# Attention, then two routed mixture-of-experts layers with a tanh edge term

A Trainium2 kernel in raw Bass, and a series of changes to it. Each change is traced through the code, then its result is given.

The kernel runs attention over `B = 4` batches, then a mixture of `E0 = 8` experts, a tanh edge term, and a second mixture of `E1 = 15` routed experts beside a shared one. The Tensor engine turns and multiplies, the Scalar engine normalises and copies out of PSUM, the Vector engine forms statistics and routes, and GpSimd takes powers for `rs` and issues the indirect gathers and scatters of token rows. Row tiles live in `xs`, `xn` and `edge`, eight tiles handled as four pairs, and the small buffers `ve` and `rs` serve one normalisation after another. Nothing is scheduled automatically: each engine runs its own program, and counted semaphores such as `x2_rstd`, `mix_ready`, `x4_made`, `x4_squared` and `m1.var` order every hand-over. On the Vector engine, `then` also holds the queue until the instruction just issued has finished.

## The inputs

The reference program's inputs, by name, type and shape:

~~~text
x: float32 [4, 256, 256]
ctx_512: float32 [4, 256, 64]
g_xattn: float32 [2]
g_ffn: float32 [2]
L0_xattn_W_k: float32 [64, 64]
L0_xattn_b_k: float32 [64]
L0_xattn_ln_gamma: float32 [256]
L0_xattn_ln_beta: float32 [256]
L0_ffn_router_w: float32 [8, 256]
L0_ffn_gate_w: float32 [8, 688, 256]
L0_ffn_up_w: float32 [8, 688, 256]
L0_ffn_down_w: float32 [8, 256, 688]
L1_xattn_W: float32 [1, 128]
L1_xattn_b: float32 [1]
L1_ffn_gate_w: float32 [15, 256]
L1_ffn_w1: float32 [15, 176, 256]
L1_ffn_w2: float32 [15, 256, 176]
L1_ffn_w3: float32 [15, 176, 256]
L1_ffn_sw1: float32 [176, 256]
L1_ffn_sw2: float32 [256, 176]
L1_ffn_sw3: float32 [176, 256]
~~~

## The kernel

This version passes the check below. Parts that the changes do not touch are left out, as marked.

~~~python
import concourse.bass as bass
from concourse import mybir
from contextlib import ExitStack
P = 128
B, N, H, D = 4, 256, 256, 64
T = B * N
NT = T // P
NS = NT // 2
AT_ONCE = 4
KH = H // P
HALF = P // 2
E0, F0 = 8, 688
E1, F1 = 15, 176
def most_halves(experts):
    return min(experts * (T // HALF), (2 * T + (HALF - 1) * experts) // HALF)
def most_tiles(experts):
    return -(-most_halves(experts) // 2)
S0, S1 = most_tiles(E0), most_tiles(E1)
ONE_LAST = most_halves(E0) < 2 * S0
LATE = S1 + NT - NS
NF0, NF1 = -(-F0 // P), -(-F1 // P)
FC0, FC1 = 120, 96
CH0 = F0 // 2
GU0, GU1 = KH * 2 * F0, KH * 2 * F1
WD0, WD1 = NF0 * H, NF1 * H
GUALL = E0 * GU0
WDALL = E0 * WD0
def second_weights():
    had_gu = had_dn = 0
    for k in range(1, E0):
        gu, dn = min(E1 + 1, k * GU0 // GU1), min(E1 + 1, k * WD0 // WD1)
        if gu > had_gu or dn > had_dn:
            yield k, had_gu, gu, had_dn, dn
        had_gu, had_dn = gu, dn
C_ID = 0
C_LT = C_ID + P
C_SLOT = C_LT + E1 * E1
C_NH = C_SLOT + 2 * S1
C_VAL = C_NH + 1
C_PAD = C_VAL + 2 * NT
C_JUNK = C_PAD + S1
C_ALL = C_JUNK + 1
H_TRI, H_ONE, H_LO, H_ALL = 0, P, 2 * P, 3 * P
RING = 4
M_CTX = 0
M_WK = M_CTX + T
M_WJ = M_WK + P
M_WI = M_WJ + P
M_ALL = M_WI + 1
M_ROWS = 80
V_GAMMA, V_BETA, V_GX, V_GF = 0, N, 2 * N, 2 * N + 2
V_ALL = 2 * N + 4
LN_EPS = 1e-5
SIM_EPS = 1e-6
SIM_SCALE = float(N) ** -0.5
NEVER = -3.0e38
UNITS = 4096.0
def build(nc, x, xt, small, vecs, router, const_f, const_h, gu0, wd0, gu1, wd1, out):
    fp32, fp16, i32, u32 = mybir.dt.float32, mybir.dt.float16, mybir.dt.int32, mybir.dt.uint32
    ALU = mybir.AluOpType
    ACT = mybir.ActivationFunctionType
    X = mybir.AxisListType.X
    rows = nc.dram_tensor("rows", (T, H), fp32).ap()
    results = nc.dram_tensor("results", (2 * T + S1 * P, H), fp32).ap()
    sums = nc.dram_tensor("sums", (T + P, H), fp32).ap()
    sums_t = sums.rearrange("(i p) h -> p i h", p=P)
    rows_t = rows.rearrange("(i p) h -> p i h", p=P)
    results_t = results[0:2 * T, :].rearrange("(i p k) h -> p i (k h)", p=P, k=2)
    x_t = x.rearrange("(i p) h -> p i h", p=P)
    xt_t = xt.rearrange("p (b n) -> p b n", b=B)
    out_t = out.rearrange("(i p) h -> p i h", p=P)
    ctx = ExitStack()
    with ctx:
        def sb(name, shape, dt=fp32):
            return ctx.enter_context(nc.sbuf_tensor(name, shape, dt))
        def sem(name):
            return ctx.enter_context(nc.semaphore(name))
        wgu = sb("wgu", [P, GUALL])
        wdn = sb("wdn", [P, WDALL])
        rows3 = sb("rows3", [P, 3 * NT * H])
        xn, edge, xs = (rows3[:, n * NT * H:(n + 1) * NT * H].rearrange("p (i h) -> p i h", h=H) for n in range(3))
        stage_dn0 = rows3[:, NT * H - WD0:NT * H]
        stage_gu0 = rows3[:, NT * H:NT * H + GU0]
        small_sb = sb("small_sb", [M_ROWS, M_ALL])
        vec_sb = sb("vec_sb", [P, V_ALL])
        router_sb = sb("router_sb", [P, KH, E0 + E1])
        cf = sb("cf", [P, C_ALL])
        ch = sb("ch", [P, H_ALL], fp16)
        neg_mean = sb("neg_mean", [P, B])
        key_sum = sb("key_sum", [P, B])
        floor = sb("floor", [P, NT])
        squares = sb("squares", [P, NT])
        fs = sb("fs", [P, NT])
        tg = sb("tg", [P, 4])
        edge_c = sb("edge_c", [P, 3])
        tanh_sum, edge_shift, edge_mean = (sb(x, [P, NT]) for x in ("tanh_sum", "edge_shift", "edge_mean"))
        z_scale, z_bias = sb("z_scale", [P, NT]), sb("z_bias", [P, NT])
        lower = sb("lower", [P, 2 * T])
        keys = edge.rearrange("d (b q) n -> d b q n", q=2)
        xT_all = xn.rearrange("p (b k) n -> p b k n", k=KH)
        values = lower[:, 0:T].rearrange("p (i d) -> p i d", d=P)
# ... lines 102 to 136 left out
        psum = [ctx.enter_context(nc.psum_tensor(f"bank{i}", [P, 512], fp32)) for i in range(8)]
# ... lines 138 to 155 left out
        shares_ready, shares_turned, shares_done = (
            sem("shares_ready"), sem("shares_turned"), sem("shares_done"))
        x2_var, x2_rstd = sem("x2_var"), sem("x2_rstd")
        mix_ready, mixed = sem("mix_ready"), sem("mixed")
        half_shared, gu_copied, z_copied, z_added, late_added = (
# ... lines 161 to 164 left out
        LARGEST = {"oh": 2 * NT * E1, "w12": 2 * NT * E1, "A": (NT + 1) * E1,
                   "lt": E1 * E1, "scmp": 2 * S1 * (E1 - 1), "owner": 2 * S1, "ownf": 2 * S1, "place": 2 * NT, "c12": 2 * NT, "rest": 2 * NT, "share": S0, "lo": 2 * NT, "hi": 2 * NT,
                   "parts": 3 * NT,
                   "L2": NT * E1, "R2": NT * E1, "top": NT * 8, "which": NT * 8}
        STAY = ("c12", "tok", "dst", "owner", "share", "ends")
# ... lines 170 to 189 left out
        class Mixture:
            def __init__(m, n, experts, tiles, chunks, wide, ahead):
# ... lines 192 to 196 left out
                m.inverse = psum[3][:, 0:tiles]
                m.var, m.rstd, m.xn_ready = sem(f"var{n}"), sem(f"rstd{n}"), sem(f"xn_ready{n}")
                m.xnT_done, m.xnT_copied = sem(f"xnT_done{n}"), sem(f"xnT_copied{n}")
                m.logits_done, m.picked = sem(f"logits_done{n}"), sem(f"picked{n}")
# ... lines 201 to 233 left out
                m.owner = work("owner", 2 * tiles, dt=i32)
        share = work("share", S0)
        last_tile = work("ends", E0, dt=i32)
        rest, parts = work("rest", 2 * NT), work("parts", 3, 2 * NT, dt=fp16)
        split = rows3[:].bitcast(fp16)[:, 0:2 * NT * 3 * S0].rearrange(
            "p (i q s) -> p i q s", q=3, s=S0)
        turned = psum[7][:, 0:3 * S0]
        norms_ready, x4_made, x4_squared, z_terms = (
            sem("norms_ready"), sem("x4_made"), sem("x4_squared"), sem("z_terms"))
        mix = [Mixture(0, E0, S0, NF0, FC0, 1), Mixture(1, E1, S1, NF1, FC1, 2)]
        def steps(step, total):
            for s in range(total):
                step(s, s % RING)
        def weights_of(eng, expert, t):
            if t <= RING:
                eng.wait_ge(w0_order, expert + 1)
            else:
                eng.wait_ge(w0_order, E0)
        def landed(n, r):
            return n * (16 // RING) + (16 - 16 // RING * r)
        def since(eng, semaphore, value):
            if value > 0:
                eng.wait_ge(semaphore, value)
        SCORES = (0, 1, 6, 3)
        block = ctx.enter_context(nc.Block())
        @block.sync
        def _(sp):
# ... lines 261 to 265 left out
            def load_expert(n):
                sp.dma_start(wgu[:, n * GU0:(n + 1) * GU0], gu0[n]).then_inc(w0_here[n], 16)
                sp.dma_start(wdn[0:FC0, n * WD0:(n + 1) * WD0], wd0[n]).then_inc(w0_here[n], 16)
            def mark_expert(n):
                sp.wait_ge(w0_here[n], 32)
                sp.nop().then_inc(w0_order, 1)
# ... lines 272 to 286 left out
            for m in mix:
# ... lines 288 to 292 left out
                if m is mix[0]:
                    for n, (k, gu_a, gu_z, dn_a, dn_z) in enumerate(second_weights()):
                        if n == 0:
                            sp.wait_ge(ends_ready, 1)
                        end = sp.value_load(last_tile[0:1, k - 1:k], min_val=1, max_val=S0)
                        sp.wait_ge(mix[0].y_done, end)
                        if gu_z > gu_a:
# ... lines 300 to 306 left out
                if m is mix[0]:
                    sp.wait_ge(y_added, 16 * S0)
                    for b in range(B):
                        sp.dma_start(xs[:, 2 * b:2 * b + 2, :], sums_t[:, 2 * b:2 * b + 2, :]).then_inc(m.y_here[b], 16)
# ... lines 311 to 322 left out
        def _(pool):
            minus_half = cf[:, C_NH:C_NH + 1].to_broadcast([P, 2])
            pool.wait_ge(const_here, 16)
            def rstd(b, var, ready, power=rs):
                pool.wait_ge(var, b + 1)
                nc.gpsimd.tensor_tensor(power[:, 2 * b:2 * b + 2], ve[:, 2 * b:2 * b + 2], minus_half,
                                        ALU.pow).then_inc(ready, 1)
            rstd(0, s_var, s_rstd, fs)
            for b in range(1, B):
                rstd(b, s_var, s_rstd, fs)
                rstd(b - 1, mix[0].var, mix[0].rstd)
            rstd(B - 1, mix[0].var, mix[0].rstd)
            def gather(m, t):
                nc.gpsimd.indirect_dma_start(
                    out=x_in[:, t % RING, :], out_offset=None, in_=rows,
                    in_offset=bass.IndirectOffsetOnAxis(ap=m.tok[:, t:t + 1], axis=0)).then_inc(m.x_loaded[t % RING], 16)
            def scatter(m, s):
                if m.n == 0:
                    since(pool, y_added, 16 * s)
                    nc.gpsimd.indirect_dma_start(
                        out=sums, out_offset=bass.IndirectOffsetOnAxis(ap=m.dst[:, s:s + 1], axis=0),
                        in_=y_sb[:, s % RING, :], in_offset=None, compute_op=ALU.add).then_inc(y_added, 16)
                else:
                    nc.gpsimd.indirect_dma_start(
                        out=results, out_offset=bass.IndirectOffsetOnAxis(ap=m.dst[:, s:s + 1], axis=0),
                        in_=y_sb[:, s % RING, :], in_offset=None).then_inc(m.y_stored[s % RING], 16)
            def ready_to_gather(m):
                pool.wait_ge(m.tokens_ready, 1)
                pool.wait_ge(m.rows_stored, 16 * B)
            def exchange(m, begun):
                lead = m.ahead + 1 + RING
                for t in range(begun, lead):
                    since(pool, m.xT_done, t - RING + 1)
                    gather(m, t)
                pool.wait_ge(m.targets_ready, 1)
                if m.n == 0:
                    pool.wait_ge(base_stored, 16 * (B + 1))
                for s in range(m.S):
                    if s + lead < m.S:
                        pool.wait_ge(m.xT_done, s + lead - RING + 1)
                        gather(m, s + lead)
                    pool.wait_ge(m.y_copied, s + 1)
                    scatter(m, s)
            ready_to_gather(mix[0])
            exchange(mix[0], 0)
            for b in range(B):
                rstd(b, x2_var, x2_rstd)
            for b in range(B):
                rstd(b, mix[1].var, mix[1].rstd)
            m1 = mix[1]
            ready_to_gather(m1)
            exchange(m1, 0)
        @block.scalar
        def _(act):
            act.dma_start(small_sb[:], small).then_inc(small_here, 16)
            act.dma_start(cf[:], const_f).then_inc(const_here, 16)
            act.dma_start(vec_sb[:], vecs.to_broadcast([P, V_ALL])).then_inc(vec_here, 16)
            def copy_kv(h):
                act.wait_ge(kv_done, h + 1)
                nc.scalar.activation(values[:, 4 * h:4 * h + 4, :].rearrange("p i d -> p (i d)"),
                                     psum[5 - h][:, :], ACT.Copy).then_inc(kv_copied, 1)
            def centre_keys(b):
                act.wait_ge(means_ready, b // 2 + 1)
                nc.scalar.activation(keys[:, b, 0, :], psum[3 + 3 * (b // 2)][:, b % 2 * N:(b % 2 + 1) * N],
                                     ACT.Identity, bias=neg_mean[:, b:b + 1]).then_inc(keys_ready, 1)
            def copy_oT(b):
                act.wait_ge(oT_done, b + 1)
                nc.scalar.activation(oT[:, 2 * b:2 * b + 2, :].rearrange("d i n -> d (i n)"),
                                     psum[2 + 5 * (b % 2)][:, 0:N], ACT.Copy).then_inc(oT_copied, 1)
            def square(b):
                act.wait_ge(sim_done, 2 * b + 2)
                for i in (2 * b, 2 * b + 1):
                    nc.scalar.activation(psum[SCORES[i % 4]][:, 0:N], psum[SCORES[i % 4]][:, 0:N], ACT.Square,
                                         accum_out=squares[:, i:i + 1]).then_inc(s_squared, 1)
            def exps(b):
                act.wait_ge(z_ready, b + 1)
                for i in (2 * b, 2 * b + 1):
                    nc.scalar.activation(z[:, i % 4, :], z[:, i % 4, :], ACT.Exp, bias=nmx[:, i:i + 1],
                                         accum_out=sm[:, i:i + 1]).then_inc(exp_done, 1)
            def norm_rows(b):
                act.wait_ge(norms_ready, b + 1)
                for i in (2 * b, 2 * b + 1):
                    nc.scalar.activation(xn[:, i, :], xs[:, i, :], ACT.Identity, bias=off[:, i:i + 1],
                                         scale=rs[:, i:i + 1]).then_inc(mix[0].xn_ready, 1)
            def copy_xnT(m, i, dst):
                act.wait_ge(m.xnT_done, i + 1)
                bank = 5 - i % 2 if m.n == 0 else i % 2
                nc.scalar.activation(dst, psum[bank][:, 0:H], ACT.Copy).then_inc(m.xnT_copied, 1)
# ... lines 411 to 418 left out
            def copy_xnTs0(b):
                for i in (2 * b, 2 * b + 1):
                    copy_xnT(mix[0], i, xT[:, i % 2, :])
# ... lines 422 to 449 left out
            def route_exps(m):
                act.wait_ge(m.shifted, 1)
                nc.scalar.activation(m.ed, m.d, ACT.Exp).then_inc(m.exps, 1)
                if m.n == 1:
                    nc.scalar.activation(m.L2.rearrange("p i e -> p (i e)"),
                                         m.L2.rearrange("p i e -> p (i e)"), ACT.Exp).then_inc(m.exps, 1)
# ... lines 456 to 471 left out
            def copy_hT(m, s, r):
                act.wait_ge(m.hT_done, s + 1)
                n = min(4, m.chunks) * P
                nc.scalar.activation(hT[0:m.wide, 0:n], psum[4][0:m.wide, 0:n], ACT.Copy,
                                     scale=0.5 / UNITS if m.n == 0 else 2.0).then_inc(m.hT_copied_a, 1)
            def second_owner(m, t):
                return act.value_load(m.owner[0:1, bass.ds(2 * t + 1, 1)], min_val=0, max_val=m.E - 1)
            def stage_down0(t):
                expert = second_owner(mix[0], t)
                weights_of(act, expert, t)
                nc.scalar.activation(stage_dn0[0:FC0, :], wdn[0:FC0, bass.ds(expert * WD0, WD0)],
                                     ACT.Copy).then_inc(mix[0].dn_staged, 1)
# ... lines 484 to 498 left out
                    tanh_half(m, s + 1, (r + 1) % 2)
                else:
                    edge_tanh(0)
                act.wait_ge(m.y_done, s + 1)
                if s == 0:
                    act.wait_ge(shares_done, 1)
                since(act, y_added, 16 * (s - RING + 1))
                nc.scalar.activation(y_sb[:, r, :], psum[7][:, 0:H], ACT.Copy,
                                     scale=share[:, s:s + 1]).then_inc(m.y_copied, 1)
                if s < m.S - (2 if ONE_LAST else 1):
                    stage_down0(s + 1)
            steps(step0, m.S)
            edge_tanh(1)
            m1 = mix[1]
            def mix_rows(b):
                act.wait_ge(mix_ready, b + 1)
                for i in (2 * b, 2 * b + 1):
                    nc.scalar.activation(xn[:, i, :], xs[:, i, :], ACT.Identity, bias=nmx[:, i:i + 1],
                                         scale=cc[:, i:i + 1]).then_inc(mixed, 1)
            def copy_xnTs(b):
                for i in (2 * b, 2 * b + 1):
                    copy_xnT(m1, i, xnT[:, i, :])
            def squares4(b):
                act.wait_ge(x4_made, 2 * b + 2)
                for i in (2 * b, 2 * b + 1):
                    nc.scalar.activation(xn[:, i, :], xs[:, i, :], ACT.Square,
                                         accum_out=squares[:, i:i + 1]).then_inc(x4_squared, 1)
            def half_norm(b):
                act.wait_ge(m1.rstd, b + 1)
                for i in (2 * b, 2 * b + 1):
                    nc.scalar.activation(xn[:, i, :], xs[:, i, :], ACT.Copy,
                                         scale=rs[:, i:i + 1]).then_inc(m1.xn_ready, 1)
            mix_rows(0)
            mix_rows(1)
            copy_xnTs(0)
            mix_rows(2)
            mix_rows(3)
            copy_xnTs(1)
            squares4(0)
            copy_xnTs(2)
            squares4(1)
            copy_xnTs(3)
            squares4(2)
            squares4(3)
            for b in range(B):
                half_norm(b)
            def act_on_shared(i):
                act.wait_ge(m1.gu_done, i + 1)
                nc.scalar.activation(th_early[:, i, :], psum[i % 2][:, 0:F1], ACT.Tanh,
                                     scale=rs[:, i:i + 1]).then_inc(m1.th_done, 1)
                if i < 2:
                    nc.scalar.activation(gu_copy[:, i, :], psum[i][:, 0:2 * F1], ACT.Copy).then_inc(gu_copied, 1)
            for i in range(NS):
                act_on_shared(i)
            def copy_z(i, t):
                act.wait_ge(m1.y_done, t + 1)
                if i == 0:
                    act.wait_ge(z_terms, 1)
                nc.scalar.activation(edge[:, i, :], psum[7][:, 0:H], ACT.Identity, bias=z_bias[:, i:i + 1],
                                     scale=z_scale[:, i:i + 1]).then_inc(z_copied, 1)
            def stage_down1(t):
                expert = second_owner(m1, t)
                nc.scalar.activation(stage_dn1[0:FC1, t % 2, :], wdn[0:FC1, bass.ds(expert * WD1 + WD1, WD1)],
                                     ACT.Copy).then_inc(m1.dn_staged, 1)
            for n, (_, gu_a, gu_z, dn_a, dn_z) in enumerate(second_weights()):
                act.wait_ge(w1_here[n], 16 * (gu_z > gu_a) + 16 * (dn_z > dn_a))
            for i in range(NS):
                copy_hT(m1, i, i % 2)
                if i >= NS - 2:
                    tanh_half(m1, i + 2, i % 2)
                copy_z(i, i)
                if i == 0:
                    act.wait_ge(m1.experts_ready, 1)
                if i < 2:
                    stage_down1(i)
                if i == 1:
                    route_exps(m1)
            def step1(s, r):
                copy_hT(m1, s + NS, r)
# ... lines 578 to 590 left out
        def _(dve):
            count = [0]
            def then(instruction):
                count[0] += 1
                instruction.then_inc(dve_step, 1)
                dve.wait_ge(dve_step, count[0])
            def did(instruction):
                count[0] += 1
                instruction.then_inc(dve_step, 1)
                return count[0]
            def after(n):
                dve.wait_ge(dve_step, n)
# ... lines 603 to 611 left out
            def rows_of_x(i):
                return xs[:, i, :]
# ... lines 614 to 623 left out
            def key_bank(h):
                return psum[3 + 3 * h][:, :].rearrange("d (b n) -> d b n", n=N)
            def key_means(h):
                dve.wait_ge(kvT_done, h + 1)
                then(nc.vector.tensor_reduce(out=key_sum[:, 2 * h:2 * h + 2], in_=key_bank(h), axis=X, op=ALU.add))
                nc.vector.tensor_scalar(neg_mean[:, 2 * h:2 * h + 2], key_sum[:, 2 * h:2 * h + 2], -1.0 / N, None,
                                        ALU.mult).then_inc(means_ready, 1)
            def gamma_keys(b):
                dve.wait_ge(keys_ready, b + 1)
                nc.vector.tensor_tensor(keys[:, b, 1, :], keys[:, b, 0, :], vec_sb[:, V_GAMMA:V_GAMMA + N],
                                        ALU.mult).then_inc(gamma_keys_ready, 1)
# ... lines 635 to 647 left out
            def centre_router():
                dve.wait_ge(router_mean, 1)
                dve.wait_ge(router_here, 16)
                nc.vector.tensor_tensor(router_sb[:], router_sb[:],
                                        psum[7][:, N:N + E0 + E1].unsqueeze(1).to_broadcast([P, KH, E0 + E1]),
                                        ALU.add).then_inc(router_ready, 1)
            def norm_terms(b):
                two = slice(2 * b, 2 * b + 2)
                dve.wait_ge(mix[0].rstd, b + 1)
                nc.vector.scalar_tensor_tensor(out=off[:, two], in0=mv[:, two, 0], scalar=-1.0, in1=rs[:, two],
                                               op0=ALU.mult, op1=ALU.mult).then_inc(norms_ready, 1)
            def score_var(b):
                two = slice(2 * b, 2 * b + 2)
                dve.wait_ge(s_squared, 2 * b + 2)
                nc.vector.scalar_tensor_tensor(out=ve[:, two], in0=squares[:, two], scalar=1.0 / N,
                                               in1=floor[:, two], op0=ALU.mult, op1=ALU.add).then_inc(s_var, 1)
# ... lines 664 to 691 left out
            score_norm(1)
            dve.wait_ge(gates_done, 1)
            nc.vector.tensor_scalar(edge_c[:, 0:1], tg[:, 1:2], 0.3, None, ALU.mult)
            nc.vector.tensor_scalar(edge_c[:, 2:3], tg[:, 1:2], -0.3 / H, None, ALU.mult)
            nc.vector.tensor_scalar(edge_c[:, 1:2], tg[:, 1:2], 0.4, None, ALU.mult).then_inc(edge_c_ready, 1)
            centre_router()
            attend(0)
            for b in range(2, B):
                score_var(b)
                score_norm(b)
                attend(b - 1)
                norm_terms(b - 2)
            attend(B - 1)
            norm_terms(B - 2)
            nc.vector.tensor_copy(val32[:], cf[:, C_VAL:C_VAL + 2 * NT])
            def route(m):
                E = m.E
                lt = cf[:, C_LT:C_LT + E1 * E1].rearrange("p (a b) -> p a b", a=E1)[:, 0:E, 0:E]
                slots = cf[:, C_SLOT:C_SLOT + 2 * S1]
                def wide(v):
                    return v.unsqueeze(2).to_broadcast([P, v.shape[1], E])
                def less_best(b):
                    two = slice(2 * b, 2 * b + 2)
                    nc.vector.tensor_tensor(m.L2[:, two], m.logits[b], wide(m.v1[:, two]), ALU.subtract)
                nc.vector.memset(m.A[:, NT, :], 0.0)
                for b in range(B):
                    dve.wait_ge(m.logits_done, 2 * b + 2)
                    ends = [did(nc.vector.max(m.top[:, 2 * b + j, :], m.logits[b][:, j, :])) for j in range(2)]
                    for j, end in enumerate(ends):
                        after(end)
                        last = did(nc.vector.max_index(m.which[:, 2 * b + j, :], m.top[:, 2 * b + j, :],
                                                       m.logits[b][:, j, :]))
                    if m.n == 1 and b < 2:
                        less_best(b)
                    if m.n == 0 and b == 1:
                        norm_terms(B - 1)
                    if m.n == 1 and b in (1, 2):
                        half_var(b - 1)
                after(last)
                for k in range(2):
                    last = did(nc.vector.tensor_tensor(
                        m.oh[:, k], slots[:, 0:E].unsqueeze(1).to_broadcast([P, NT, E]),
                        wide(m.which[:, :, k]), ALU.is_equal))
                after(last)
                nc.vector.tensor_tensor(m.A[:, 0:NT, :], m.oh[:, 0], m.oh[:, 1], ALU.add).then_inc(m.picked, 1)
                if m.n == 0:
                    nc.vector.memset(hh1[:, :, F1:NF1 * FC1], 0.0)
                if m.n == 1:
                    less_best(2)
                    less_best(3)
                    half_var(2)
                if m.n == 0:
                    then(nc.vector.tensor_tensor(m.d, m.v2, m.v1, ALU.subtract))
                    nc.vector.tensor_tensor(m.d, m.d, rs[:], ALU.mult).then_inc(m.shifted, 1)
                else:
                    nc.vector.tensor_tensor(m.d, m.v2, m.v1, ALU.subtract)
                dve.wait_ge(m.ranks_done, 1)
                then(nc.vector.tensor_scalar(m.filled, m.ranks[:, NT, :], float(HALF - 1), None, ALU.add))
                then(nc.vector.tensor_scalar(m.tl, m.filled, 6, None, ALU.logical_shift_right))
                if m.n == 1:
                    half_var(3)
                then(nc.vector.tensor_tensor(m.lt, lt, m.tl.unsqueeze(1).to_broadcast([P, E, E]), ALU.mult))
                then(nc.vector.tensor_reduce(out=m.base, in_=m.lt, axis=X, op=ALU.add))
                then(nc.vector.scalar_tensor_tensor(
                    out=m.R2, in0=m.base.unsqueeze(1).to_broadcast([P, NT, E]), scalar=float(HALF),
                    in1=m.ranks[:, 0:NT, :], op0=ALU.mult, op1=ALU.add))
                then(nc.vector.tensor_tensor(m.w12, m.oh,
                                             m.R2.unsqueeze(1).to_broadcast([P, 2, NT, E]), ALU.mult))
                with nc.allow_low_precision("the places are whole numbers below 4096"):
                    then(nc.vector.tensor_reduce(out=m.place, in_=m.w12.rearrange("p k i e -> p (k i) e"),
                                                 axis=X, op=ALU.add))
                then(nc.vector.tensor_scalar(m.hi, m.place, 7, None, ALU.logical_shift_right))
                nc.vector.tensor_scalar(m.lo, m.place, P - 1, None, ALU.bitwise_and)
                then(nc.vector.tensor_tensor(
                    hi1[:, :, 0:m.S], slots[:, 0:m.S].unsqueeze(1).to_broadcast([P, 2 * NT, m.S]),
                    m.hi.unsqueeze(2).to_broadcast([P, 2 * NT, m.S]), ALU.is_equal))
                for i in range(2 * NT):
                    nc.vector.tensor_scalar(lo1[:, i, :], ch[:, H_LO:H_LO + P], m.lo[:, i:i + 1], val32[:, i:i + 1],
                                            ALU.is_equal, ALU.mult).then_inc(m.onehots_ready, 1)
            def tokens(m):
                dve.wait_ge(m.inverse_done, 1)
                then(nc.vector.tensor_scalar(m.dst, m.inverse, -1.0, 0.0, ALU.add, ALU.max))
                nc.vector.tensor_scalar(m.tok, m.dst, 1, None, ALU.logical_shift_right).then_inc(m.tokens_ready, 1)
            def owners(m):
                E = m.E
                then(nc.vector.tensor_tensor(m.incl, m.base, m.tl, ALU.add))
                then(nc.vector.tensor_tensor(
                    m.scmp[0:1], cf[0:1, C_SLOT:C_SLOT + 2 * m.S].unsqueeze(2).to_broadcast([1, 2 * m.S, E - 1]),
                    m.incl[0:1, 0:E - 1].unsqueeze(1).to_broadcast([1, 2 * m.S, E - 1]), ALU.is_ge))
                then(nc.vector.tensor_reduce(out=m.ownf[0:1, :], in_=m.scmp[0:1], axis=X, op=ALU.add))
                nc.vector.tensor_copy(m.owner[0:1, :], m.ownf[0:1, :]).then_inc(m.experts_ready, 1)
            def targets(m):
                if m.n == 0:
                    then(nc.vector.tensor_scalar(m.pad, m.inverse, 0.0, cf[:, C_JUNK:C_JUNK + 1],
                                                 ALU.is_equal, ALU.mult))
                    nc.vector.tensor_tensor(m.dst, m.tok, m.pad, ALU.add).then_inc(m.targets_ready, 1)
                else:
# ... lines 789 to 809 left out
            def split_shares(m):
# ... lines 811 to 816 left out
                for q in range(3):
                    nc.vector.tensor_tensor(split[:, :, q], hi1[:, :, 0:S0],
                                            parts[:, q].unsqueeze(2).to_broadcast([P, 2 * NT, S0]),
                                            ALU.mult).then_inc(shares_ready, 1)
                then(nc.vector.reciprocal(m.pad, m.pad))
            def sum_shares():
                dve.wait_ge(shares_turned, 1)
                then(nc.vector.tensor_reduce(out=share, in_=turned.rearrange("p (q s) -> p s q", q=3), axis=X,
                                             op=ALU.add))
                nc.vector.tensor_tensor(share, share, mix[0].pad, ALU.mult).then_inc(shares_done, 1)
            def copy_hT(m, s, r):
                dve.wait_ge(m.hT_done, s + 1)
                nc.vector.tensor_scalar(hT[0:m.wide, 4 * P:NF0 * P], psum[5][0:m.wide, 0:(NF0 - 4) * P], 0.5 / UNITS, None,
                                        ALU.mult).then_inc(m.hT_copied_v, 1)
# ... lines 831 to 851 left out
            def copy_xT(m, t, r):
                dve.wait_ge(m.xT_done, t + 1)
                nc.vector.tensor_copy(xT[:, r, :], psum[6][:, 0:H]).then_inc(m.xT_copied, 1)
            def second_owner(m, t):
                return dve.value_load(m.owner[0:1, bass.ds(2 * t + 1, 1)], min_val=0, max_val=m.E - 1)
            def stage_gate_up0(t, expert, c):
                half = slice(2 * c * CH0, 2 * (c + 1) * CH0)
                kept_gu = stage_gu0.rearrange("p (k f) -> p k f", k=KH)[:, :, half]
                for k in range(KH):
                    nc.vector.tensor_copy(kept_gu[:, k, :], wgu[:, bass.ds(expert * GU0 + (k * 4 + 2 * c) * CH0, 2 * CH0)]
                                          ).then_inc(mix[0].gu_staged, 1)
            def stage_gate_up1(t):
                expert = second_owner(mix[1], t)
                nc.vector.tensor_copy(stage_gu1[:, t % 2, :], wgu[:, bass.ds(expert * GU1 + GU1, GU1)]
                                      ).then_inc(mix[1].gu_staged, 1)
# ... lines 867 to 913 left out
            def second(b):
                dve.wait_ge(mix[0].y_here[b], 16)
                stats(rows_of_x, b, LN_EPS, 1.0, x2_var)
            def mix_terms(b):
                two = slice(2 * b, 2 * b + 2)
                dve.wait_ge(x2_rstd, b + 1)
                then(nc.vector.tensor_scalar(cc[:, two], rs[:, two], edge_c[:, 1:2], 1.0, ALU.mult, ALU.add))
                nc.vector.scalar_tensor_tensor(out=nmx[:, two], in0=mv[:, two, 0], scalar=-1.0, in1=cc[:, two],
                                               op0=ALU.mult, op1=ALU.mult).then_inc(mix_ready, 1)
            def add_edge(b):
                dve.wait_ge(edge_ready, 2 * b + 2)
                for i in (2 * b, 2 * b + 1):
                    dve.wait_ge(mixed, i + 1)
                    nc.vector.tensor_tensor(xs[:, i, :], edge[:, i, :], xn[:, i, :], ALU.add).then_inc(x4_made, 1)
            def half_var(b):
                two = slice(2 * b, 2 * b + 2)
                dve.wait_ge(x4_squared, 2 * b + 2)
                nc.vector.tensor_scalar(ve[:, two], squares[:, two], 4.0 / H, 4.0 * LN_EPS,
                                        ALU.mult, ALU.add).then_inc(m1.var, 1)
            dve.wait_ge(edge_c_ready, 1)
            for h in range(2):
                four = slice(4 * h, 4 * h + 4)
                dve.wait_ge(edge_th, 4 * h + 4)
                then(nc.vector.tensor_scalar(edge_shift[:, four], tanh_sum[:, four], edge_c[:, 2:3], None, ALU.mult))
                for i in range(4 * h, 4 * h + 4):
                    nc.vector.tensor_scalar(edge[:, i, :], edge[:, i, :], edge_c[:, 0:1], edge_shift[:, i:i + 1],
                                            ALU.mult, ALU.add).then_inc(edge_ready, 1)
                nc.vector.tensor_scalar(edge_mean[:, four], edge_shift[:, four], -1.0, edge_c[:, 0:1], ALU.mult, ALU.add)
            second(0)
            second(1)
            mix_terms(0)
            for b in range(B):
                if b + 2 < B:
                    second(b + 2)
                if b + 1 < B:
                    mix_terms(b + 1)
                add_edge(b)
            def scale_scores():
                dve.wait_ge(m1.rstd, B)
                nc.vector.scalar_tensor_tensor(out=m1.d, in0=m1.d, scalar=2.0, in1=rs[:], op0=ALU.mult, op1=ALU.mult)
                nc.vector.scalar_tensor_tensor(
                    out=m1.L2, in0=m1.L2, scalar=2.0, in1=rs[:].unsqueeze(2).to_broadcast([P, NT, E1]),
                    op0=ALU.mult, op1=ALU.mult).then_inc(m1.shifted, 1)
                nc.vector.tensor_tensor(z_bias[:], mv[:, :, 0], edge_mean[:], ALU.add)
                nc.vector.scalar_tensor_tensor(out=z_scale[:], in0=rs[:], scalar=tg[:, 3:4], in1=rs[:],
                                               op0=ALU.mult, op1=ALU.mult).then_inc(z_terms, 1)
            def hidden_early(i):
                gate_up = gu_copy[:, i, :] if i < 2 else psum[i % 2][:, 0:2 * F1]
                dve.wait_ge(m1.th_done, i + 1)
                if i < 2:
                    dve.wait_ge(gu_copied, i + 1)
                since(dve, m1.hT_done, i - 1)
                nc.vector.scalar_tensor_tensor(out=hh1[:, i % 2, 0:F1], in0=th_early[:, i, :], scalar=1.0,
                                               in1=gate_up[:, 0:F1], op0=ALU.add, op1=ALU.mult).then_inc(half_shared, 1)
                dve.wait_ge(half_shared, i + 1)
                nc.vector.tensor_tensor(hh1[:, i % 2, 0:F1], hh1[:, i % 2, 0:F1], gate_up[:, F1:2 * F1],
                                        ALU.mult).then_inc(m1.h_made, 1)
            def add_early(i):
                dve.wait_ge(z_copied, i + 1)
                nc.vector.tensor_tensor(xs[:, i, :], edge[:, i, :], xs[:, i, :], ALU.add).then_inc(z_added, 1)
            route(m1)
            hidden_early(0)
            tokens(m1)
            scale_scores()
            hidden_early(1)
            owners(m1)
            dve.wait_ge(m1.experts_ready, 1)
            for n, (_, gu_a, gu_z, dn_a, dn_z) in enumerate(second_weights()):
                dve.wait_ge(w1_here[n], 16 * (gu_z > gu_a) + 16 * (dn_z > dn_a))
            hidden_early(2)
            stage_gate_up1(0)
            copy_xT(m1, 0, 0)
            hidden_early(3)
            stage_gate_up1(1)
# ... lines 988 to 1006 left out
            def add_late(i):
                dve.wait_ge(z_copied, i + 1)
                nc.vector.tensor_tensor(xs[:, i, :], edge[:, i, :], xs[:, i, :], ALU.add).then_inc(late_added, 1)
# ... lines 1010 to 1020 left out
        def _(pe):
            mm = nc.tensor.matmul
            def turn(dst, src):
                return nc.tensor.transpose(dst, src, cf[:, C_ID:C_ID + P])
            ctx_all = small_sb[0:D + 1, M_CTX:M_CTX + T]
            wk = small_sb[0:D + 1, M_WK:M_WK + P]
            def keep_warm(n, bank=1):
                for _ in range(n):
                    mm(psum[bank][:, 0:2 * P], ones, filler, start=True, stop=True)
            def keys_of(h):
                mm(psum[3 + 3 * h][:, :], wk, ctx_all[:, h * 512:(h + 1) * 512], start=True,
                   stop=True).then_inc(kvT_done, 1)
            def turn_keys(h):
                for i in range(4):
                    b = 2 * h + i // 2
                    pe.wait_ge(keys_ready, b + 1)
                    last = turn(psum[5 - h][:, i * P:(i + 1) * P], keys[:, b, 0, i % 2 * P:(i % 2 + 1) * P])
                last.then_inc(kv_done, 1)
# ... lines 1039 to 1080 left out
            def inverse(m):
                for i in range(2 * NT):
                    pe.wait_ge(m.onehots_ready, i + 1)
                    last = mm(m.inverse, lo1[:, i, :], hi1[:, i, 0:m.S], start=(i == 0), stop=(i == 2 * NT - 1))
                    if m.n == 0 and i % 2 == 1 and i < 2 * NT - 4:
                        mm(psum[1][:, 0:D], ones, filler[:, 0:D], start=True, stop=True)
                last.then_inc(m.inverse_done, 1)
# ... lines 1088 to 1098 left out
            def edges(h):
                mm(psum[h][:, :], wj, ctx_all[:, h * 512:(h + 1) * 512], start=True,
                   stop=True).then_inc(sj_done, 1)
            def turn_pair(b):
                for i in (2 * b, 2 * b + 1):
                    turn_x1(i)
                pe.wait_ge(router_ready, 1)
                for i in (2 * b, 2 * b + 1):
                    logits(mix[0], i, xT[:, i % 2, :])
# ... lines 1108 to 1132 left out
            FIRST, SECOND = slice(0, HALF), slice(HALF, P)
# ... lines 1134 to 1139 left out
            def turn_h(m, s, r):
                rows = hh if m.n == 0 else hh1[:, r, :]
                pe.wait_ge(m.h_made, (s + 1) * (2 if m.n == 0 else 1))
                if m.n == 0 and s == 0:
                    pe.wait_ge(si_copied, 1)
                for j in range(m.chunks):
# ... lines 1146 to 1159 left out
            def owner(m, t):
                return pe.value_load(m.owner[0:1, bass.ds(2 * t, 1)], min_val=0, max_val=m.E - 1)
            def gate_up0(t, r):
# ... lines 1163 to 1166 left out
                for c in range(2):
                    if t == 0 and c == 1:
                        pe.wait_ge(first_staged, KH)
                    else:
# ... lines 1171 to 1178 left out
            def down0(s, r):
# ... lines 1180 to 1182 left out
                since(pe, m.y_copied, s)
                if ONE_LAST and s == m.S - 1:
                    down(m, s, lambda j: wdn[0:FC0, bass.ds(at + j * H, H)], None)
                else:
# ... lines 1187 to 1217 left out
            def gate_up_shared(r, src):
                def weights(k):
                    return wgu[:, k * 2 * F1:(k + 1) * 2 * F1]
                gate_up1(r, src, weights, weights)
            def gate_up_slots(t, r):
# ... lines 1223 to 1225 left out
                gate_up1(r, xT[:, r, :], lambda k: wgu[:, bass.ds(at + k * 2 * F1, 2 * F1)],
                         lambda k: stage_gu1[:, t % 2, k * 2 * F1:(k + 1) * 2 * F1])
            pe.wait_ge(mix[0].y_copied, S0)
            pe.wait_ge(edge_th, NT)
            turn_x4(0)
# ... lines 1231 to 1243 left out
            def down_shared(t):
                def weights(j):
                    return wdn[0:FC1, j * H:(j + 1) * H]
                down(m1, t, weights, weights)
# ... lines 1248 to 1279 left out
def _constants():
    import numpy as np
    c = np.zeros((P, C_ALL), np.float32)
    c[:, C_ID:C_ID + P] = np.eye(P)
    c[:, C_LT:C_LT + E1 * E1] = np.tril(np.ones((E1, E1)), -1).ravel()
# ... lines 1285 to 1288 left out
    c[:, C_PAD:C_PAD + S1] = 2 * T + 1 + P * np.arange(S1)[None] + np.arange(P)[:, None]
    c[:, C_JUNK] = T + np.arange(P)
    half = np.concatenate([np.triu(np.ones((P, P)), 1), np.ones((P, P)),
                           np.broadcast_to(np.arange(P), (P, P))], 1)
    return c, half.astype(np.float16)
def kernel(**inputs):
# ... lines 1295 to 1311 left out
    def split(w, halves):
        e, f, _ = w.shape
        return w.reshape(e, halves, f // halves, KH, P).transpose(0, 4, 3, 1, 2)
    def shared_first(w, s):
        return np.concatenate([s[None], w], 0)
# ... lines 1317 to 1321 left out
    def in_chunks(d, chunks, wide):
        e, f, h = d.shape
        out = np.zeros((e, chunks * wide, h), f32)
        out[:, :f] = d
        return out.reshape(e, chunks, wide, h).transpose(0, 2, 1, 3).reshape(e, wide, chunks * h)
# ... lines 1327 to 1336 left out
    aps = [nc.dram_tensor(k, v.shape, mybir.dt.from_np(v.dtype), kind="ExternalInput").ap() for k, v in arrays.items()]
    out = nc.dram_tensor("out", (T, H), mybir.dt.float32, kind="ExternalOutput").ap()
# ... lines 1339 to 1342 left out
~~~

## The check

Each version is built for the chip and then run in the instruction-level simulator with its race detector on. The run must end, and the outputs must be finite and agree with the reference within bounds. A version can fail by a data race (a PSUM bank conflict among them), a semaphore race, a deadlock, NaN or inf, wrong values, a read of memory that it has not written, or a refusal by the build. The simulator fills memory that was never written with NaN and refuses most reads of bytes that still belong to an earlier tile.

## Change 1, to the kernel above

~~~diff
--- before.py
+++ after.py
@@ -725,8 +725,8 @@
                         less_best(b)
                     if m.n == 0 and b == 1:
                         norm_terms(B - 1)
-                    if m.n == 1 and b in (1, 2):
-                        half_var(b - 1)
+                    if m.n == 1 and b == 1:
+                        half_var(2)
                 after(last)
                 for k in range(2):
                     last = did(nc.vector.tensor_tensor(
@@ -739,7 +739,7 @@
                 if m.n == 1:
                     less_best(2)
                     less_best(3)
-                    half_var(2)
+                    half_var(3)
                 if m.n == 0:
                     then(nc.vector.tensor_tensor(m.d, m.v2, m.v1, ALU.subtract))
                     nc.vector.tensor_tensor(m.d, m.d, rs[:], ALU.mult).then_inc(m.shifted, 1)
@@ -748,8 +748,6 @@
                 dve.wait_ge(m.ranks_done, 1)
                 then(nc.vector.tensor_scalar(m.filled, m.ranks[:, NT, :], float(HALF - 1), None, ALU.add))
                 then(nc.vector.tensor_scalar(m.tl, m.filled, 6, None, ALU.logical_shift_right))
-                if m.n == 1:
-                    half_var(3)
                 then(nc.vector.tensor_tensor(m.lt, lt, m.tl.unsqueeze(1).to_broadcast([P, E, E]), ALU.mult))
                 then(nc.vector.tensor_reduce(out=m.base, in_=m.lt, axis=X, op=ALU.add))
                 then(nc.vector.scalar_tensor_tensor(
@@ -948,6 +946,8 @@
                 if b + 1 < B:
                     mix_terms(b + 1)
                 add_edge(b)
+                if b >= 2:
+                    half_var(b - 2)
             def scale_scores():
                 dve.wait_ge(m1.rstd, B)
                 nc.vector.scalar_tensor_tensor(out=m1.d, in0=m1.d, scalar=2.0, in1=rs[:], op0=ALU.mult, op1=ALU.mult)
~~~

The four `half_var` calls move earlier in the Vector engine's order: pairs 0 and 1 into the `add_edge` loop, pairs 2 and 3 to earlier points of `route(m1)`. Two things are to be checked: whether every `x4_squared` wait can be met without Vector work queued behind it, and whether `mix_terms` has finished with `rs`, and GpSimd with `ve`, before they are rewritten for `mix[1]`.

In the loop `half_var(0)` waits for `x4_squared` at 2, behind `mix_rows(3)` and `copy_xnTs(1)` on the Scalar queue. `mix_terms(3)`, in the same trip, gives `mix_ready` its 4 earlier, and tiles 0 to 3 come from `add_edge(0)` and `add_edge(1)`. `half_var(1)` waits at 4 and adds `copy_xnTs(2)`, tiles 4 and 5 from `add_edge(2)`. In `route(m1)` the waits at 6 and 8 add only `copy_xnTs(3)`, tiles 6 and 7 from `add_edge(3)`, issued before `route(m1)`. No wait depends on Vector work behind it.

`mix_terms(b)` waits for `x2_rstd` at b + 1, so GpSimd has finished reading pair b of `ve`. Its `then(...)` holds the queue until the instruction reading `rs[:, two]` has finished. All four calls precede `half_var(0)`. The `half_var` calls run once each in the order 0, 1, 2, 3, so `m1.var` at b + 1 means pair b is written, and only then does `rstd` overwrite that pair of `rs`. `mix_rows` uses `cc` and `nmx`, and `scale_scores` reads `rs` behind `m1.rstd` at 4.

Verdict: it passes the check.

Result: the version passed the check.

## Change 2, on top of change 1

~~~diff
--- before.py
+++ after.py
@@ -739,7 +739,7 @@
                 if m.n == 1:
                     less_best(2)
                     less_best(3)
-                    half_var(3)
+                    half_var(2)
                 if m.n == 0:
                     then(nc.vector.tensor_tensor(m.d, m.v2, m.v1, ALU.subtract))
                     nc.vector.tensor_tensor(m.d, m.d, rs[:], ALU.mult).then_inc(m.shifted, 1)
@@ -748,6 +748,8 @@
                 dve.wait_ge(m.ranks_done, 1)
                 then(nc.vector.tensor_scalar(m.filled, m.ranks[:, NT, :], float(HALF - 1), None, ALU.add))
                 then(nc.vector.tensor_scalar(m.tl, m.filled, 6, None, ALU.logical_shift_right))
+                if m.n == 1:
+                    half_var(3)
                 then(nc.vector.tensor_tensor(m.lt, lt, m.tl.unsqueeze(1).to_broadcast([P, E, E]), ALU.mult))
                 then(nc.vector.tensor_reduce(out=m.base, in_=m.lt, axis=X, op=ALU.add))
                 then(nc.vector.scalar_tensor_tensor(
~~~

In `route(m1)`, the call after `less_best(3)` becomes `half_var(2)`, and `half_var(3)` returns to its place after `m.tl`, while the call at `b == 1` stays. Two things are to be checked: whether every write of pair 2 of `ve` is ordered against the GpSimd `rstd` that reads it, and whether `m1.var` reaches 4 only once pair 3 of `ve` is written.

At `b == 1` of `route(m1)`, `half_var(2)` writes `ve[:, 4:6]` and raises `m1.var` from 2 to 3. GpSimd's `rstd(2, mix[1].var, mix[1].rstd)` waits for 3 and reads `ve[:, 4:6]`. After `less_best(3)` the Vector engine issues `half_var(2)` again, and its `x4_squared` wait at 6 is already met. Between the two calls it waits on `m.logits_done` at 6 and 8 and on its own `dve_step`. Its last wait on GpSimd is `x2_rstd` at 4, in `mix_terms(3)`; `dve.wait_ge(m1.rstd, B)` comes in `scale_scores`, after `route(m1)`. The second write of `ve[:, 4:6]` is unordered against that read, which is a data race.

The calls now run 0, 1, 2, 2, 3, five increments. The fourth belongs to pair 2, yet `rstd(3, ...)` takes it as pair 3 and may read `ve[:, 6:8]` while it still holds the `x2_var` value. That second fault could give wrong numbers on a chip, whereas the rewrite of pair 2 stores equal ones. The race on pair 2 is met first, because the write precedes its own increment.

Verdict: it fails with a data race.

Result: the version failed with a data race.

~~~text
RaceCondition: Single-core race (core 0)
WRITE(ve) without proper synchronization with prior op READ(ve) which is Pool instruction #60, but this WRITE is only synchronized with Pool instructions through #57.
Prior Instruction I-433 :  PL TensorTensor wait:S[var1]>=3 out=[dt.float32@rs_set+4:[[8, 128], [1, 2]]] in=[dt.float32@ve_set+4:[[8, 128], [1, 2]], dt.float32@cf_set+399:[[440, 128], [0, 2]]] op=AluOpType.pow  update:S[rstd1]++1
Current Instruction I-3444 : DVE TensorScalarPtr wait:S[x4_squared]>=6 out=[dt.float32@ve_set+4:[[8, 128], [1, 2]]] in=[dt.float32@squares_set+4:[[8, 128], [1, 2]], 0.015625, 0.00004] op0=AluOpType.mult reverse0=False op1=AluOpType.add reverse1=False apply_transpose=False is_tensor_scalar_addr=False is_scalar_tensor_tensor=False is_tensor_tensor_scan=False negate_second_output=False  update:S[var1]++1
~~~

## Change 3, on top of change 1

~~~diff
--- before.py
+++ after.py
@@ -365,9 +365,11 @@
                     scatter(m, s)
             ready_to_gather(mix[0])
             exchange(mix[0], 0)
+            rstd(0, x2_var, x2_rstd)
+            rstd(1, x2_var, x2_rstd)
             for b in range(B):
-                rstd(b, x2_var, x2_rstd)
-            for b in range(B):
+                if b + 2 < B:
+                    rstd(b + 2, x2_var, x2_rstd)
                 rstd(b, mix[1].var, mix[1].rstd)
             m1 = mix[1]
             ready_to_gather(m1)
@@ -532,13 +534,13 @@
             mix_rows(1)
             copy_xnTs(0)
             mix_rows(2)
+            squares4(0)
+            copy_xnTs(1)
             mix_rows(3)
-            copy_xnTs(1)
-            squares4(0)
+            squares4(1)
             copy_xnTs(2)
-            squares4(1)
+            squares4(2)
             copy_xnTs(3)
-            squares4(2)
             squares4(3)
             for b in range(B):
                 half_norm(b)
~~~

The GpSimd queue now interleaves the `x2_var` and `mix[1].var` `rstd` calls, and the Scalar engine issues `squares4` earlier among `mix_rows` and `copy_xnTs`. Two things are to be checked: whether each `squares4(b)` can start without Scalar work queued behind it, and whether the GpSimd order of `x2_rstd` and `mix[1].rstd` is compatible with the Vector order of `mix_terms` and `half_var`.

`squares4(b)` waits for `x4_made` at 2b + 2, given by `add_edge(b)`, which waits for `mixed` up to 2b + 2 from `mix_rows(b)`. On the Scalar queue `squares4(0)` follows `mix_rows(2)`, and `squares4(1)` to `squares4(3)` follow `mix_rows(3)`. Each has its own `mix_rows(b)` ahead of it, so none needs Scalar work behind it.

GpSimd now issues `x2_rstd` pairs 0, 1 and 2, then `rstd(0, mix[1].var, mix[1].rstd)`, and only then `rstd(3, x2_var, x2_rstd)`. The Vector engine, in trip b = 2, issues `mix_terms(3)`, `add_edge(2)` and then `half_var(0)`. The Trainium skill's page "PSUM — Partial Sum Buffer" calls the GpSimd, Vector and Scalar queues strict FIFO, so nothing passes a blocked head.

The circle closes there. `mix_terms(3)` waits for `x2_rstd` at 4, which stands at 3. The fourth increment sits behind GpSimd's wait for `mix[1].var` at 1, which stands at 0. The first increment of `mix[1].var` is in `half_var(0)`, queued behind `mix_terms(3)`. The Scalar engine stops too, in `mix_rows(3)`, waiting for `mix_ready` at 4.

Verdict: it deadlocks.

Result: the version deadlocked.

~~~text
DeadlockException: Deadlock detected!
simulate(): machine quiescent with 24 timeline(s) still parked — deadlock:
  core 0 I-1313: parked on SemWait { wait: SyncWait { sync_type: semaphore, id: 159, ant_name: Some("mix_ready"), wait_mode: sem_ge_imm, wait_value: Some(4), wait_reg: None }, receive_overhead_ns: 8 }
  core 0 I-1314: parked on DeviceAcquire { device: Engine { engine: Activation, component: WAIT_STAGE }, role: OTHER, parts: DeviceParts { mask: 65535, mode: 0 } }
  core 0 I-1316: parked on DeviceAcquire { device: Engine { engine: Activation, component: WAIT_STAGE }, role: OTHER, parts: DeviceParts { mask: 65535, mode: 0 } }
  core 0 I-1317: parked on DeviceAcquire { device: Engine { engine: Activation, component: WAIT_STAGE }, role: OTHER, parts: DeviceParts { mask: 65535, mode: 0 } }
[cut]
~~~
